# A change to a kernel

A Trainium2 kernel in Tile. Each change is traced through the code before it is run; then its result is given, and at the end why.

## The inputs

From the reference program:

~~~python
kernel_name = 'mk_recurrent_d2_jaxref_r4_2f8faf'
~~~

The reference program's inputs, by name, type and shape:

~~~text
L0_attn_x: float32 [2, 2048, 256]
L0_attn_qkv_w: float32 [256, 768]
L0_attn_qkv_b: float32 [768]
L0_attn_rq_w: float32 [256, 64]
L0_attn_rq_b: float32 [64]
L0_attn_rkv_w: float32 [256, 128]
L0_attn_rkv_b: float32 [128]
L0_attn_rout_w: float32 [64, 256]
L0_attn_rout_b: float32 [256]
L0_attn_out_w: float32 [256, 256]
L0_attn_out_b: float32 [256]
L0_attn_gl_w: float32 [16, 1]
L0_attn_gr_w: float32 [16, 1]
L0_ffn_Wr: float32 [8, 256]
L0_ffn_W1: float32 [8, 256, 1024]
L0_ffn_b1: float32 [8, 1024]
L0_ffn_Wo: float32 [1024, 256]
L0_ffn_bo: float32 [256]
L0_ffn_gamma: float32 [256]
L0_ffn_beta: float32 [256]
L1_attn_ln1_g: float32 [256]
L1_attn_ln1_b: float32 [256]
L1_attn_w_qkv: float32 [256, 768]
L1_attn_b_qkv: float32 [768]
L1_attn_w_out: float32 [256, 256]
L1_attn_b_out: float32 [256]
L1_attn_ln2_g: float32 [256]
L1_attn_ln2_b: float32 [256]
L1_attn_w1: float32 [256, 1024]
L1_attn_b1: float32 [1024]
L1_attn_w2: float32 [1024, 256]
L1_attn_b2: float32 [256]
L1_ffn_wqkv: float32 [2, 256, 1536]
L1_ffn_q_scale: float32 [2, 64]
L1_ffn_k_scale: float32 [2, 64]
L1_ffn_wo: float32 [2, 512, 256]
L1_ffn_ln_g: float32 [2, 256]
L1_ffn_ln_b: float32 [2, 256]
L1_ffn_w1: float32 [2, 256, 1364]
L1_ffn_b1: float32 [2, 1364]
L1_ffn_w2: float32 [2, 682, 256]
L1_ffn_b2: float32 [2, 256]
~~~

## The kernel

This version passes the check below. Parts that the changes do not touch are left out, as marked.

~~~python
from contextlib import ExitStack
import concourse.bass as bass
import concourse.tile as tile
from concourse import mybir
from concourse._compat import with_exitstack
F32 = mybir.dt.float32
AF = mybir.ActivationFunctionType
ALU = mybir.AluOpType
AX = mybir.AxisListType
P = 128
B, S, D = 2, 2048, 256
NT = B * S // P
TPB = S // P
GT = 4
GW = GT * P
NG = NT // GT
GPB = NG // B
E, FF = 8, 1024
I32 = mybir.dt.int32
FT = NT + E - 1
DH, INNER, HID = 64, 512, 682
HC = 6
BIG = 1e30
CAP = 1e29
@with_exitstack
def kernel_body(ctx: ExitStack, tc: tile.TileContext, io: dict, col: dict):
    nc = tc.nc
    ordered = {e.engine for e in (nc.tensor, nc.vector, nc.scalar, nc.gpsimd)}
    PS = bass.MemoryType.PSUM
    def sb(pool, shape, tag, bufs=None):
        kw = {} if bufs is None else {"bufs": bufs}
        return pool.tile(list(shape), F32, name=tag, tag=tag, **kw)
    const = ctx.enter_context(tc.tile_pool(name="const", bufs=1, side="left"))
    ps = ctx.enter_context(tc.tile_pool(name="ps", bufs=2, space=PS))
    def bank(tag):
        return ps.tile([P, 512], F32, name=tag, tag=tag, bufs=4 if tag == "s" else 2)
# ... lines 37 to 44 left out
    def cc(name, i=0, p=P):
        return cols[0:p, col[name] + i : col[name] + i + 1]
    rmem = ctx.enter_context(tc.tile_pool(name="rmem", bufs=1, space=bass.MemoryType.DRAM))
    rows_r, rows_s = (
        rmem.tile([B * S, D], F32, name=n).rearrange("(n p) d -> p n d", p=P) for n in ("rows_r", "rows_s")
    )
    ysort = rmem.tile([FT * P, D], F32, name="ysort")
    ati = const.tile([P, NT], I32, name="ati", tag="ati")
    def copy(i, out, in_):
        if i % 2:
            nc.scalar.copy(out, in_)
        else:
            nc.vector.tensor_copy(out, in_)
    def bc(ap, axis, shape):
        return ap.unsqueeze(axis).to_broadcast(list(shape))
    def ln_moments(pool, mv, i, pieces):
        st = sb(pool, [P, 2, 6], "ln_st", 2)
        for j, piece in enumerate(pieces):
            nc.vector.bn_stats(st[:, j, :], piece)
        nc.vector.bn_aggr(mv[:, i, :], st[:, 0 : len(pieces), :].rearrange("p a b -> p (a b)"))
    def ln_rsqrt(rs, mv, eps):
        n = mv.shape[1]
        nc.gpsimd.tensor_scalar(rs, mv[:, :, 1], eps, 1.0, ALU.add, ALU.mult)
        nc.gpsimd.tensor_tensor(rs, rs, nhalf[:, 0:n], ALU.pow)
    def normalize(out, in_, mv, rs, i):
        nc.vector.tensor_scalar(out, in_, mv[:, i, 0:1], rs[:, i : i + 1], ALU.subtract, ALU.mult)
    def in_turn(*lanes):
        order = []
        for i, (a, b, lane) in enumerate(lanes):
            total, at = sum(w for w, _ in lane), 0.0
            for w, do in lane:
                order.append((a + (b - a) * (at + w / 2) / total, i, len(order), do))
                at += w
        for _, _, _, do in sorted(order, key=lambda x: x[:3]):
            do()
    def soften(pr, sc, mask, mn):
        nc.vector.tensor_tensor_reduce(pr, sc, mask, 1.0, CAP, ALU.add, ALU.min, mn)
# ... lines 82 to 126 left out
    def collect16(pts, strips, acc, blk, nk, vs):
        for k in range(nk):
            for v in range(2):
                for pt, s in zip(pts, strips):
                    nc.tensor.matmul(
                        acc[v][32 * s : 32 * s + 32, blk, :],
                        lhsT=vs[k][64 * v : 64 * v + 64, 32 * s : 32 * s + 32],
                        rhs=pt[64 * v : 64 * v + 64, k, :],
                        start=(k == 0),
                        stop=(k == nk - 1),
                    )
    def sums():
        return [bank("acc").rearrange("p (b q) -> p b q", q=P) for _ in range(2)]
    def sums_out(pool, acc):
        aT = sb(pool, [P, 2, 2, P], "aT", 2)
        for v in range(2):
            copy(v, aT[:, v, :, :], acc[v][:, 0:2, :])
        return aT
# ... lines 145 to 159 left out
    def project_q(hT, w, q, bq, c):
        mm = bank("s")
        for k in range(2):
            nc.tensor.matmul(mm, lhsT=w[:, k, c * P : (c + 1) * P], rhs=hT[:, k, :], start=(k == 0), stop=(k == 1))
        m3 = mm.rearrange("p (b q) -> p b q", q=64)
        be, bo = bq
        nc.scalar.activation(q[:, c, :, 0, :], m3, AF.Identity, bias=be[:, c : c + 1], scale=cc("even"))
        nc.vector.tensor_scalar(q[:, c, :, 1, :], m3, cc("odd"), bo[:, c : c + 1], ALU.mult, ALU.add)
    def project_k(hT, w, kT, bk, c):
        mm = bank("s")
        for k in range(2):
            nc.tensor.matmul(
                mm, lhsT=w[:, k, D + c * P : D + (c + 1) * P], rhs=hT[:, k, :], start=(k == 0), stop=(k == 1)
            )
        if c:
            nc.scalar.activation(kT[:, c, P:], mm, AF.Identity, bias=cc(bk, c))
        else:
            nc.vector.tensor_scalar(kT[:, c, P:], mm, cc(bk, c), None, ALU.add)
    def project_v(pool, hT, w, bv, t):
# ... lines 179 to 192 left out
    def masked_biases(pool, name):
        be = sb(pool, [P, 2], "bqe", 1)
        bo = sb(pool, [P, 2], "bqo", 1)
        b = cols[:, col[name] : col[name] + 2]
        nc.vector.tensor_scalar(be, b, cc("even"), None, ALU.mult)
        nc.vector.tensor_scalar(bo, b, cc("odd"), None, ALU.mult)
        return be, bo
    def turned_out(pool, o):
        tp = bank("tp")
        for b in range(2):
            nc.tensor.transpose(tp[:, b * P : (b + 1) * P], o[:, b, :], ident)
        oT = sb(pool, [P, 2, 2, 64], "oT")
        nc.scalar.copy(oT.rearrange("p e b q -> p b e q"), tp[:, 0 : 2 * P].rearrange("p (b e q) -> p b e q", b=2, e=2))
        return oT
    def times_out(oT, w):
        mm = bank("s")[:, 0:D]
        for e in range(2):
            nc.tensor.matmul(
                mm, lhsT=oT[:, e, :, :].rearrange("p b q -> p (b q)"), rhs=w[:, e, :], start=(e == 0), stop=(e == 1)
            )
        return mm
    def load_halves(pool, name):
        n = io[name].shape[-1]
        t = sb(pool, [P, n], name, 1)
        for h in range(2):
            nc.sync.dma_start(t[64 * h : 64 * h + 64, :], io[name][h : h + 1, :].to_broadcast([64, n]))
        return t
    def load_rows(pool, name):
        t = sb(pool, [P, io[name].shape[-1]], name, 1)
        nc.sync.dma_start(t, io[name].to_broadcast([P, io[name].shape[-1]]))
        return t
    xin = io["L0_attn_x"].rearrange("b (n p) d -> p (b n) d", p=P)
    with ExitStack() as l0_ctx, tc.manual_schedule(engines=ordered):
        def pool(name, bufs, side, ctx=l0_ctx):
            return ctx.enter_context(tc.tile_pool(name=name, bufs=bufs, side=side))
        dram = l0_ctx.enter_context(tc.tile_pool(name="dram", bufs=1, space=bass.MemoryType.DRAM))
# ... lines 229 to 231 left out
        exi = l0.tile([P, FT], I32, name="exi", tag="exi")
        xsort = dram.tile([FT * P, D], F32, name="xsort")
# ... lines 234 to 259 left out
        before = cst_a[:, 520:648]
# ... lines 261 to 273 left out
        nc.vector.tensor_scalar(brq[:, 0:1], cc("a_brq", p=64), cc("even", p=64), None, ALU.mult)
        nc.vector.tensor_scalar(brq[:, 1:2], cc("a_brq", p=64), cc("odd", p=64), None, ALU.mult)
        def prep(g):
            d = {}
# ... lines 278 to 280 left out
            def moments(t):
                if not t:
                    d["mv"] = sb(xp, [P, GT, 2], "ln_mv", 3)
                    d["rs"] = sb(xp, [P, GT], "ln_rs", 3)
                ln_moments(xp, d["mv"], t, [xg[:, t, :]])
            def turn(c):
                tp = bank("tp")
                for t in range(GT):
                    nc.tensor.transpose(tp[:, t * P : (t + 1) * P], xg[:, t, c * P : (c + 1) * P], ident)
                copy(c, xT[:, c, :], tp)
# ... lines 291 to 315 left out
            def two(shape, tag):
                return [sb(xp, shape, f"{tag}{i}") for i in range(2)]
            def ranks():
                ones = sb(xp, [P, P], "ones")
                nc.vector.memset(ones, 1.0)
                d["rank"] = sb(xp, [P, NT, E], "rank")
                d["total"] = sb(xp, [P, NT, E], "total")
                for name, m in (("rank", before), ("total", ones)):
                    mm = bank("s")[:, 0 : NT * E]
                    nc.tensor.matmul(mm, lhsT=m, rhs=flat, start=True, stop=True)
                    nc.vector.tensor_copy(d[name].rearrange("p t e -> p (t e)"), mm)
# ... lines 327 to 355 left out
            def places_of():
                row = d["row"]
                nc.vector.tensor_tensor(row, d["upto"], d["total"], ALU.subtract)
                nc.vector.tensor_tensor(row, row, d["rank"], ALU.add)
                nc.vector.tensor_tensor(row, row, bc(d["first"], 1, [P, NT, E]), ALU.add)
                nc.vector.tensor_tensor(row, row, oh, ALU.mult)
                at = sb(xp, [P, NT], "at")
                nc.vector.tensor_reduce(at, row, AX.X, ALU.add)
                nc.vector.tensor_copy(ati, at)
            def experts_of():
                past = sb(xp, [P, FT, E], "past")
                nc.vector.tensor_tensor(past, bc(places, 2, [P, FT, E]), bc(d["end"], 1, [P, FT, E]), ALU.is_ge)
                ex = sb(xp, [P, FT], "ex")
                nc.vector.tensor_reduce(ex, past, AX.X, ALU.add)
                nc.vector.tensor_scalar(ex, ex, float(E - 1), None, ALU.min)
                nc.vector.tensor_copy(exi, ex)
            return [(1, ranks), (1, running), (1, ends), (1, places_of), (1, experts_of)]
        def send(t):
            nc.gpsimd.indirect_dma_start(
                xsort, bass.IndirectOffsetOnAxis(ap=ati[:, t : t + 1], axis=0), xn[:, t, :], None
            )
        pm = []
        sorted_tiles = {}
        def open_experts():
            x_ctx.close()
            pm.append(pool("pm", 1, "right"))
        def expert_load(i):
            e = nc.sync.value_load(exi[0:1, i : i + 1], min_val=0, max_val=E - 1)
            d = sorted_tiles[i] = {}
            d["w"] = sb(pm[0], [P, 2 * FF + FF // P], "w1", 3)
            nc.sync.dma_start(d["w"], io["W1b"][bass.ds(e, 1), :, :].rearrange("o p n -> p (o n)"))
            d["xs"] = sb(pm[0], [P, D], "xs", 3)
            nc.sync.dma_start(d["xs"], xsort[i * P : (i + 1) * P, :])
        def expert(i):
# ... lines 390 to 421 left out
            def second(half):
                if not half:
                    d["mm"] = bank("s")
                mm, n = d["mm"], FF // P // 2
# ... lines 426 to 436 left out
            def end():
                y = d["y"]
                normalize(y, y, d["mv"], d["rs"], 0)
                nc.gpsimd.tensor_tensor(y, y, gamma, ALU.mult)
                nc.gpsimd.tensor_tensor(y, y, beta, ALU.add)
                nc.sync.dma_start(ysort[i * P : (i + 1) * P, :], y)
# ... lines 443 to 459 left out
        def head(g):
            d = groups[g] = {}
            gi = g % GPB
            nl = 16 * gi
            xT = xTa[:, :, g * GW : (g + 1) * GW]
            def begin():
                d["q"] = sb(pa, [P, 2, 2 * GT, 2, 64], "q")
                d["kT"] = sb(pa, [P, 2, P + GW], "kT")
                d["rq"] = sb(pa, [64, 2 * GT, 2, 64], "rq")
                d["pooled"] = sb(pa, [P, 2, 64], "pooled")
                d["rk"] = sb(pa, [64, 64], "rk")
                d["rv"] = sb(pa, [P, 32], "rv")
                if gi:
                    nc.gpsimd.tensor_copy(d["kT"][:, :, 0:P], groups[g - 1]["kT"][:, :, GW:])
                    nc.gpsimd.tensor_copy(d["pooled"], groups[g - 1]["pooled"])
                    nc.gpsimd.tensor_copy(d["rk"], groups[g - 1]["rk"])
                else:
                    nc.gpsimd.memset(d["pooled"], 0.0)
                    nc.gpsimd.memset(d["rk"], 0.0)
            def pool_tokens():
                nc.vector.tensor_reduce(
                    d["pooled"][:, :, nl : nl + 16], xT.rearrange("p k (l w) -> p k l w", w=32), AX.X, ALU.add
                )
            def latent_queries():
                mm = bank("s")
                for k in range(2):
                    nc.tensor.matmul(mm[0:64, :], lhsT=rqw[:, k, :], rhs=xT[:, k, :], start=(k == 0), stop=(k == 1))
                m3 = mm[0:64, :].rearrange("p (b q) -> p b q", q=64)
                rq = d["rq"]
                nc.scalar.activation(rq[:, :, 0, :], m3, AF.Identity, bias=brq[:, 0:1], scale=cc("even", p=64))
                nc.vector.tensor_scalar(rq[:, :, 1, :], m3, cc("odd", p=64), brq[:, 1:2], ALU.mult, ALU.add)
            def latent_keys():
                mm = bank("s")
                pooled = d["pooled"]
                for k in range(2):
                    nc.tensor.matmul(
                        mm[0:64, 0:16],
                        lhsT=rkvw[:, k, 0:64],
                        rhs=pooled[:, k, nl : nl + 16],
                        start=(k == 0),
                        stop=(k == 1),
                    )
                nc.scalar.activation(
                    d["rk"][:, nl : nl + 16], mm[0:64, 0:16], AF.Identity, bias=cc("a_brk", p=64), scale=1.0 / 32
                )
                mm = bank("s")
                for v in range(2):
                    for k in range(2):
                        nc.tensor.matmul(
                            mm[64 * v : 64 * v + 64, 0:32],
                            lhsT=pooled[:, k, :],
                            rhs=rkvw[:, k, 64 + 32 * v : 96 + 32 * v],
                            start=(k == 0),
                            stop=(k == 1),
                        )
                nc.vector.scalar_tensor_tensor(d["rv"], mm[:, 0:32], 1.0 / 32, brv, ALU.mult, ALU.add)
            lane = [(0.5, begin), (0.5, pool_tokens)]
            lane += [(1, lambda c=c: project_q(xT, wqkv, d["q"], (bqe, bqo), c)) for c in range(2)]
            lane += [(1, lambda c=c: project_k(xT, wqkv, d["kT"], "a_bk", c)) for c in range(2)]
            return lane + [(1, latent_queries), (1, latent_keys)]
        def project_values(n):
            g, t = n // GT, n % GT
            values[n] = project_v(pa, xTa[:, :, g * GW : (g + 1) * GW], wqkv, bv, t)
# ... lines 523 to 549 left out
        def scale_latent(n):
            pr, zl = scores["latent", n]
            nc.vector.tensor_scalar(zl, zl, 1e-30, None, ALU.max)
            nc.vector.reciprocal(zl, zl)
            nc.vector.tensor_tensor(pr, pr, bc(zl, 3, [P, 2, 2, 64]), ALU.mult)
        def turn_latent(n):
            pr, _ = scores.pop(("latent", n))
            tp = bank("tp")
            for blk in range(2):
                nc.tensor.transpose(
                    tp[:, blk * P : (blk + 1) * P], pr[:, blk, :, :].rearrange("p v j -> p (v j)"), ident
                )
            pt = turns["latent", n] = sb(pa, [P, 2, P], "ptl", 2)
            nc.scalar.copy(pt.rearrange("p k q -> p (k q)"), tp[:, 0 : 2 * P])
# ... lines 564 to 574 left out
        def split(i):
            n, j = divmod(i, 4)
            return n, j // 2, ((0, 1), (2, 3))[j % 2], min(3, 2 * (n % TPB) + j // 2 + 1)
        def score(i):
            n, blk, strips, nk = split(i)
            if i % 4 == 0:
                zss[n] = sb(pa, [P, 2, 2, 4], "zs", 3)
            d = groups[n // GT]
            scores[i] = weigh16(pa, d["q"], d["kT"], 2 * (n % GT) + blk, nk, mask_a[blk], strips, zss[n], blk)
        def turn(i):
            turns[i] = turned(pa, scores.pop(i))
        def total(i):
            n, blk, strips, nk = split(i)
            keys = [(m, h) for m in (n - 1, n) for h in range(2)][blk : blk + 3][3 - nk :]
            collect16(turns.pop(i), strips, accs[n], blk, nk, [values[m][:, h, :] for m, h in keys])
        def latent_out(n):
            d = outs[n] = {}
            def take():
                d["latT"] = sb(pa, [64, 2, P], "latT")
                for v in range(2):
                    copy(v, d["latT"][32 * v : 32 * v + 32], accs[n][v][32 * v : 32 * v + 32, 2:4, :])
# ... lines 596 to 616 left out
            return take, spread
        def finish(n):
            d = outs[n]
            def take():
                acc = accs.pop(n)
                d["aT"] = sums_out(pa, acc)
                zs = zss[n]
                nc.vector.tensor_scalar(zs, zs, 1e-30, None, ALU.max)
                nc.vector.reciprocal(zs, zs)
            def divide():
                d["o"] = divided(pa, d["aT"], zss.pop(n))
            lo = lambda: d["o"].rearrange("p b v s d -> p (b v s) d")
            def weigh():
                d["g1"] = sb(pa, [P, 16, 16], "g1")
                nc.gpsimd.tensor_tensor(d["g1"], lo(), bc(gl, 1, [P, 16, 16]), ALU.mult)
                nc.gpsimd.tensor_tensor(d["g1"], d["g1"], d["g2"], ALU.add)
                nc.gpsimd.tensor_tensor(lo(), lo(), d["rem"], ALU.subtract)
            def gate():
                d["gate"] = sb(pa, [P, 16], "gate")
                nc.vector.tensor_reduce(d["gate"], d["g1"], AX.X, ALU.add)
                nc.scalar.activation(d["gate"], d["gate"], AF.Exp, scale=-1.0)
            def mix():
                nc.vector.tensor_scalar(d["gate"], d["gate"], 1.0, None, ALU.add)
                nc.vector.reciprocal(d["gate"], d["gate"])
                nc.vector.tensor_tensor(lo(), lo(), bc(d["gate"], 2, [P, 16, 16]), ALU.mult)
                nc.gpsimd.tensor_tensor(lo(), lo(), d["rem"], ALU.add)
            def back():
                d["oT"] = turned_out(pa, d["o"].rearrange("p b v s d -> p b (v s d)"))
            def out():
                s = sb(pa, [P, D], "s")
                nc.vector.tensor_tensor(s, times_out(d["oT"], outw), bout, ALU.add)
                nc.sync.dma_start(rows_s[:, n, :], s)
                del outs[n]
            return [take, divide, weigh, gate, mix, back, out]
        def attention(g):
            lane = []
            none = lambda: None
            for n in range(GT * g, GT * (g + 1)):
                take, divide, weigh, gate, mix, back, out = finish(n - 1) if n else [none] * 7
                take_latent, spread = latent_out(n)
                ahead = [none] * 4
                if n + 1 < NT:
                    ahead = [lambda f=f, n=n: f(n + 1) for f in (weigh_latent, scale_latent, turn_latent, project_values)]
                among = [
                    [[take], [divide, lambda n=n: total_latent(n)], [weigh]],
                    [[take_latent], [gate], []],
                    [[mix, spread], [ahead[0]], [back]],
                    [[ahead[3], ahead[1]], [out], [ahead[2]]],
                ]
                for j in range(4):
                    i = 4 * n + j
                    lane += [(1, lambda i=i: turn(i))] + [(0.3, f) for f in among[j][0]]
                    if i + 1 < 4 * NT:
                        lane.append((1, lambda i=i: score(i + 1)))
                    lane += [(0.3, f) for f in among[j][1]] + [(1, lambda i=i: total(i))]
                    lane += [(0.3, f) for f in among[j][2]]
            return lane
        in_turn((0, 1, prep(0)), (0.5, 1.5, prep(1)), (0.9, 1.8, head(0)))
        project_values(0)
        weigh_latent(0)
        score(0)
        scale_latent(0)
        turn_latent(0)
# ... lines 680 to 683 left out
        for g in range(NG):
            lanes = [(0, 1, attention(g))]
            if g < NG - 1:
                lanes.append((0.05, 0.75, head(g + 1)))
            if g == 0:
                lanes += [(0.3 * k, 0.3 * k + 0.35, prep(2 + k)) for k in range(3)]
            if g == 1:
                lanes += [(0.16 * k, 0.16 * k + 0.25, prep(5 + k)) for k in range(3)]
                lanes += [(0.6, 0.68, route()), (0.7, 1, sends[0:11])]
            if g == 2:
                lanes.append((0, 0.56, sends[11:]))
                lanes.append((0.57, 0.62, [(1, open_experts)] + [(1, lambda i=i: expert_load(i)) for i in range(2)]))
            share, due = [], weight * shares[g]
            while flow and (due > 0 or g == NG - 1):
                due -= flow[0][0]
                share.append(flow.pop(0))
            if share:
                lanes.append((1 - shares[g] if g == 2 else 0, shares[g] if g == NG - 1 else 1, share))
            in_turn(*lanes)
        for step in finish(NT - 1):
            step()
    wd = ctx.enter_context(tc.tile_pool(name="wd", bufs=1, side="left"))
    gres = ctx.enter_context(tc.tile_pool(name="gres", bufs=1, side="right"))
    G = sb(gres, [P, NT, D], "G")
    with tc.tile_pool(name="pd", bufs=2, side="left") as pd, tc.manual_schedule(engines=ordered):
        NR, NM = 2 * NG, 2 * NT
        wqkv, wo, w1, w2 = {}, {}, {}, {}
        def load_wqkv(l):
            wqkv[l] = sb(wd, [P, 2, 3 * INNER], "d_wqkv")
            nc.sync.dma_start(wqkv[l], io["L1_ffn_wqkv"][l].rearrange("(k p) n -> p k n", p=P))
        def load_wo(l):
            wo[l] = sb(wd, [P, INNER // P, D], "d_wo")
            nc.sync.dma_start(wo[l], io["d_wo"][l].rearrange("(k p) n -> p k n", p=P))
        def load_w12(l):
            w1[l] = sb(wd, [P, 2, 2, HC * P], "d_w1")
            nc.sync.dma_start(
                w1[l].rearrange("p k a n -> p k (a n)"), io["d_w1"][l].rearrange("(k p) n -> p k n", p=P)
            )
            w2[l] = sb(wd, [P, HC, D], "d_w2")
            nc.sync.dma_start(w2[l], io["d_w2"][l].rearrange("(k p) n -> p k n", p=P))
# ... lines 724 to 737 left out
        def head64(u):
            return slice(64 * u, 64 * u + 64)
# ... lines 740 to 782 left out
        def group(r):
            return slice((r % NG) * GT, (r % NG) * GT + GT)
        def shifted_rows(what, r):
            if (what, r) not in shifted:
                xs = shifted[what, r] = sb(pd, [P, GT, P], what)
                if r % GPB == 0:
                    nc.gpsimd.memset(xs[0:1, 0, :], 0.0)
            return shifted[what, r]
        def shift(what, r, x, t0=0, nt=GT):
            xs, h = shifted_rows(what, r), x[:, :, P:D]
            b = t0 + nt
            c = min(b, GT - 1)
            nc.sync.dma_start(xs[1:113, t0:b, :], h[0:112, t0:b, :])
            nc.sync.dma_start(xs[113:128, t0:b, :], h[112:127, t0:b, :])
            if t0 < c:
                nc.sync.dma_start(xs[0:1, t0 + 1 : c + 1, :], h[127:128, t0:c, :])
            if b == GT and r % GPB < GPB - 1:
                nc.sync.dma_start(shifted_rows(what, r + 1)[0:1, 0, :], h[127:128, GT - 1, :])
        def head(r):
            x = G[:, group(r), :]
            lane = []
            if r < NG:
                d = {}
                def fetch():
                    d["mv"] = sb(pd, [P, GT, 2], "h_mv", 2)
                    d["rs"] = sb(pd, [P, GT], "h_rs", 2)
                    nc.sync.dma_start(x, xin[:, group(r), :])
                    d["sg"] = sb(pd, [P, GT, D], "sg", 1)
                    nc.sync.dma_start(d["sg"], rows_s[:, group(r), :])
                    d["yg"] = sb(pd, [P, GT, D], "yg", 1)
                def gather(t):
                    n = r * GT + t
                    nc.gpsimd.indirect_dma_start(
                        d["yg"][:, t, :], None, ysort, bass.IndirectOffsetOnAxis(ap=ati[:, n : n + 1], axis=0)
                    )
                def residual(t):
                    nc.gpsimd.tensor_tensor(d["sg"][:, t, :], d["sg"][:, t, :], d["yg"][:, t, :], ALU.mult)
                    nc.vector.tensor_tensor(x[:, t, :], x[:, t, :], d["sg"][:, t, :], ALU.add)
                    ln_moments(pd, d["mv"], t, [x[:, t, :]])
                lane.append((0.1, fetch))
                lane += [(0.3, lambda t=t: gather(t)) for t in range(GT)]
                lane.append((3, lambda: None))
                lane.append((1, lambda: nc.scalar.activation(d["yg"], d["yg"], AF.Silu)))
                lane += [(1, lambda t=t: residual(t)) for t in range(GT)]
                lane.append((0.1, lambda: nc.sync.dma_start(rows_r[:, group(r), :], x)))
                lane.append((1, lambda: ln_rsqrt(d["rs"], d["mv"], 1e-5)))
                lane.append((2, lambda: None))
                for t in range(GT):
                    lane.append((1, lambda t=t: normalize(x[:, t, :], x[:, t, :], d["mv"], d["rs"], t)))
            lane.append((0.1, lambda: shift("xs_a", r, x)))
            def turn(c):
                if r not in heads:
                    heads[r] = sb(pd, [P, 2, GW], "hT")
                tp = bank("tp")
                for t in range(GT):
                    nc.tensor.transpose(
                        tp[:, t * P : (t + 1) * P], shifted["xs_a", r][:, t, :] if c else x[:, t, 0:P], ident
                    )
                copy(c, heads[r][:, c, :], tp)
            return lane + [(1, lambda: turn(0)), (2, lambda: None), (1, lambda: turn(1))]
        def turn_tile(m, j):
            if m < 0 or f"{j}T" in tiles[m]:
                return
            d = tiles[m]
            if j:
                dst = d["1T"] = sb(pd, [P, 4, 2 * P], "kT", 3)
                if m % TPB:
                    nc.gpsimd.tensor_copy(dst[:, :, 0:P], tiles[m - 1]["1T"][:, :, P:])
                dst = dst[:, :, P:]
            else:
                dst = d["0T"] = sb(pd, [P, 4, P], "qT", 3)
            tp = bank("tp")
            for c in range(4):
                nc.tensor.transpose(
                    tp[:, c * P : (c + 1) * P],
                    d["sq"][:, j, 2 * c : 2 * c + 2, :].rearrange("p h d -> p (h d)"),
                    ident,
                )
            copy(j, dst, tp.rearrange("p (c q) -> p c q", c=4))
        def prepare(m):
            l, r, t = m // NT, m // GT, m % GT
            d = tiles[m] = {}
            def begin():
                d["tab"] = tab = sb(pd, [P, 4, 2, 32], "tab")
                nc.gpsimd.tensor_tensor(tab, bc(base[:, m % TPB, :, :], 2, [P, 4, 2, 32]), rw[:, l], ALU.mult)
                d["qk"] = sb(pd, [P, 2, 8, DH], "scr", 5)
            def project(j):
                mm = bank("s")
                for k in range(2):
                    nc.tensor.matmul(
                        mm,
                        lhsT=heads[r][:, k, t * P : (t + 1) * P],
                        rhs=wqkv[l][:, k, j * INNER : (j + 1) * INNER],
                        start=(k == 0),
                        stop=(k == 1),
                    )
                copy(j + 1, d["qk"][:, j, :, :], mm.rearrange("p (h d) -> p h d", h=8))
            def values():
                v = d["v"] = sb(pd, [P, 2, 4, DH + 1], "v", 4)
                nc.gpsimd.memset(v[:, :, :, DH : DH + 1], 1.0)
                mm = bank("s").rearrange("p (b n) -> p b n", b=2)
                for b in range(2):
                    for k in range(2):
                        for w in range(2):
                            nc.tensor.matmul(
                                mm[64 * w : 64 * w + 64, b, :],
                                lhsT=heads[r][:, k, t * P + 64 * b : t * P + 64 * b + 64],
                                rhs=wqkv[l][:, k, 2 * INNER + 256 * w : 2 * INNER + 256 * w + 256],
                                start=(k == 0),
                                stop=(k == 1),
                            )
                nc.scalar.copy(v[:, :, :, 0:DH], mm.rearrange("p b (h d) -> p b h d", h=4))
            def square():
                d["sq"] = sb(pd, [P, 2, 8, DH], "scr", 5)
                nc.scalar.activation(d["sq"], d["qk"], AF.Square)
            def cross(hf):
                if not hf:
                    d["r2"] = sb(pd, [P, 2, 8, DH], "scr", 5)
                nc.gpsimd.tensor_tensor(
                    d["r2"][:, :, :, 32 * hf : 32 * hf + 32],
                    d["qk"][:, :, :, 32 - 32 * hf : 64 - 32 * hf],
                    bc(d["tab"][:, 2:4, hf, :], 2, [P, 2, 8, 32]),
                    ALU.mult,
                )
            def lengths():
                inv = d["inv"] = sb(pd, [P, 2, 8], "inv")
                nc.vector.tensor_reduce(inv, d["sq"], AX.X, ALU.add)
                nc.vector.tensor_scalar(inv, inv, 1e-24, None, ALU.max)
                nc.gpsimd.tensor_tensor(
                    inv.rearrange("p a h -> p (a h)"), inv.rearrange("p a h -> p (a h)"), nhalf, ALU.pow
                )
            def straight():
                nc.vector.tensor_tensor(
                    d["sq"],
                    d["qk"],
                    bc(d["tab"][:, 0:2, :, :].rearrange("p a h d -> p a (h d)"), 2, [P, 2, 8, DH]),
                    ALU.mult,
                )
            def join():
                nc.vector.tensor_tensor(d["sq"], d["sq"], d["r2"], ALU.add)
            def scale():
                nc.vector.tensor_tensor(d["sq"], d["sq"], bc(d["inv"], 3, [P, 2, 8, DH]), ALU.mult)
            return [
                (0.5, begin),
                (2, lambda: project(0)),
                (2, lambda: project(1)),
                (1, lambda: turn_tile(m - 1, 0)),
                (1, square),
                (1, lambda: turn_tile(m - 1, 1)),
                (1, lambda: cross(0)),
                (1, lengths),
                (2, values),
                (1, lambda: cross(1)),
                (1, straight),
                (1, join),
                (1, scale),
            ]
        def score(i):
            n, blk = i // 2, i % 2
            scores[i] = weigh64(tiles[n]["0T"], tiles[n]["1T"], blk, min(3, i % (2 * TPB) + 1))
        def turn_weights(i):
            turns[i] = turned(pd, scores.pop(i))
        def sum_block(i):
            n, blk = i // 2, i % 2
            if not blk:
                accs[n] = [
                    bank("acc")[:, 0 : 4 * (DH + 1)].rearrange("p (b u d) -> p b u d", b=2, u=2) for _ in range(2)
                ]
            keys = [(m, b) for m in (n - 1, n) for b in range(2)][blk : blk + 3][3 - min(3, i % (2 * TPB) + 1) :]
            collect64(turns.pop(i), accs[n], blk, [tiles[m]["v"][:, b, :, :] for m, b in keys])
        def divide(n):
            acc = accs.pop(n)
            rz = sb(pd, [P, 2, 2, 2], "rz")
            for w in range(2):
                nc.vector.tensor_copy(rz[:, w, :, :], acc[w][:, :, :, DH])
            nc.vector.reciprocal(rz, rz)
            o = outs[n] = sb(pd, [P, 2, 2, 2, DH], "o")
            for w in range(2):
                nc.vector.tensor_tensor(
                    o[:, :, :, w, :], acc[w][:, :, :, 0:DH], bc(rz[:, w, :, :], 3, [P, 2, 2, DH]), ALU.mult
                )
        def turn_out(n):
            o = outs[n]
            tp = bank("tp")
            for u in range(2):
                for b in range(2):
                    i = 2 * u + b
                    nc.tensor.transpose(
                        tp[:, i * P : (i + 1) * P], o[:, b, u, :, :].rearrange("p w d -> p (w d)"), ident
                    )
            oT = outs[n] = sb(pd, [P, 2, 2, 2, 64], "oT")
            for u in range(2):
                copy(
                    u,
                    oT[:, u, :, :, :].rearrange("p e b q -> p b e q"),
                    tp[:, u * 256 : (u + 1) * 256].rearrange("p (b e q) -> p b e q", b=2, e=2),
                )
        def project_tile(n):
            r, t = n // GT, n % GT
            oT = outs.pop(n)
            mm = bank("s")
            for c in range(4):
                nc.tensor.matmul(
                    mm[:, 0:D],
                    lhsT=oT[:, c // 2, c % 2, :, :].rearrange("p b q -> p (b q)"),
                    rhs=wo[n // NT][:, c, :],
                    start=(c == 0),
                    stop=(c == 3),
                )
            if r not in x1s:
                x1s[r] = sb(pd, [P, GT, D], "x1")
            nc.vector.tensor_tensor(x1s[r][:, t, :], mm[:, 0:D], G[:, n % NT, :], ALU.add)
            if n == NT - 1:
                load_wo(1)
        def finish(n):
            return [(0.5, lambda: divide(n)), (0.5, lambda: turn_out(n)), (1, lambda: project_tile(n))]
        def attention(r):
            lane = []
            for i in range(2 * GT * r, 2 * GT * (r + 1)):
                done = finish(i // 2 - 1) if i % 2 == 0 and i else []
                lane.append((1, lambda i=i: turn_weights(i)))
                lane += done[0:1]
                if i + 1 < 2 * NM:
                    lane.append((1, lambda i=i: score(i + 1)))
                lane += done[1:2]
                lane.append((1, lambda i=i: sum_block(i)))
                lane += done[2:3]
            return lane
        def forward(r, t0=0, nt=GT):
            d = {}
            l, g = r // NG, r % NG
            ts, w = range(t0, t0 + nt), nt * P
            def begin():
                d["x1"] = x1s[r]
                shift("xs_b", r, d["x1"], t0, nt)
                d["mv"] = sb(pd, [P, GT, 2], "f_mv", 2)
                d["rs"] = sb(pd, [P, GT], "f_rs", 2)
                d["h2"] = sb(pd, [P, GT, P], "h2", 1)
                d["h2T"] = sb(pd, [P, 2, GW], "h2T", 1)
            def moments(t):
                ln_moments(pd, d["mv"], t, [d["x1"][:, t, 0:P], shifted["xs_b", r][:, t, :]])
            def norm(t):
                xs = shifted["xs_b", r]
                normalize(d["h2"][:, t, :], d["x1"][:, t, 0:P], d["mv"], d["rs"], t)
                normalize(xs[:, t, :], xs[:, t, :], d["mv"], d["rs"], t)
            def turn(c):
                tp = bank("tp")
                for i, t in enumerate(ts):
                    nc.tensor.transpose(
                        tp[:, i * P : (i + 1) * P], shifted["xs_b", r][:, t, :] if c else d["h2"][:, t, :], ident
                    )
                out = d["h2T"][:, c, 0:w]
                if c:
                    nc.scalar.activation(out, tp[:, 0:w], AF.Identity, bias=cc(f"d_lb{l}", c), scale=cc(f"d_lg{l}", c))
                else:
                    nc.vector.tensor_scalar(out, tp[:, 0:w], cc(f"d_lg{l}", c), cc(f"d_lb{l}", c), ALU.mult, ALU.add)
            def widen(cs):
                if "u" not in d:
                    d["u"] = sb(pd, [P, HC, GW], "u", 1)
                for c in cs:
                    ga = []
                    for a in (1, 0):
                        mm = bank("s")[:, 0:w]
                        for k in range(2):
                            nc.tensor.matmul(
                                mm,
                                lhsT=w1[l][:, k, a, c * P : (c + 1) * P],
                                rhs=d["h2T"][:, k, 0:w],
                                start=(k == 0),
                                stop=(k == 1),
                            )
                        ga.append(mm)
                    ge = sb(pd, [P, GW], "ge")[:, 0:w]
                    nc.scalar.activation(ge, ga[0], AF.Gelu, bias=cc(f"d_b1g{l}", c))
                    nc.vector.scalar_tensor_tensor(
                        d["u"][:, c, 0:w], ga[1], cc(f"d_b1a{l}", c), ge, ALU.add, ALU.mult
                    )
            def narrow(t):
                x1, i = d["x1"][:, t, :], t - t0
                nc.gpsimd.tensor_tensor(x1, x1, rows[:, l, 0:D], ALU.add)
                mm = bank("s")
                for c in range(HC):
                    nc.tensor.matmul(
                        mm[:, 0:D],
                        lhsT=d["u"][:, c, i * P : (i + 1) * P],
                        rhs=w2[l][:, c, :],
                        start=(c == 0),
                        stop=(c == HC - 1),
                    )
                nc.vector.tensor_tensor(G[:, g * GT + t, :], mm[:, 0:D], x1, ALU.add)
            lane = [(0.1, begin), (3, lambda: None)]
            lane += [(0.7, lambda t=t: moments(t)) for t in ts]
            lane += [(1, lambda: ln_rsqrt(d["rs"][:, t0 : t0 + nt], d["mv"][:, t0 : t0 + nt, :], 1e-5))]
            lane += [(0.5, lambda: None)]
            lane += [(0.7, lambda t=t: norm(t)) for t in ts]
            lane += [(0.7, lambda c=c: turn(c)) for c in range(2)] + [(0.5, lambda: None)]
            lane += [(5, lambda: widen(range(0, 3))), (5, lambda: widen(range(3, 6)))]
            lane += [(2.5, lambda t=t: narrow(t)) for t in ts]
            if l:
                gg = G[:, g * GT + t0 : g * GT + t0 + nt, :]
                lane.append((0.5, lambda: nc.scalar.activation(gg, gg, AF.Silu)))
            if r == NG - 1:
                lane.append((0, lambda: load_w12(1)))
            return lane
        begin, *rest = head(0)
        begin[1]()
        load_rest()
        in_turn((0, 1, rest))
        in_turn((0, 1, prepare(0)), (0.8, 1.8, prepare(1)))
        score(0)
        for r in range(NR):
            lanes = [(0, 1, attention(r))]
            ahead = [prepare(m) for m in range(GT * r + 2, min(GT * r + GT + 2, NM))]
            if r == NG - 1:
                ahead.insert(2, [(0, lambda: load_wqkv(1)), (8, lambda: None)])
            if r == NR - 1:
                ahead.append([(1, lambda j=j: turn_tile(NM - 1, j)) for j in range(2)])
            lanes.append((0, 1 if r < NR - 1 else 0.5, sum(ahead, [])))
            if r < NR - 1:
                lanes.append((0, 0.45, head(r + 1)))
            if r:
                lanes.append((0.17, 1 if r < NR - 1 else 0.66, forward(r - 1)))
            if r == NR - 1:
                lanes.append((0.7, 1, forward(r, 0, 2)))
            in_turn(*lanes)
        in_turn((0, 0.5, finish(NM - 1)), (0, 1, forward(NR - 1, 2, 1)))
        in_turn((0, 1, forward(NR - 1, 3, 1)))
    cw_qkv = sb(wd, [P, 2, 3 * D], "d_wqkv")
    nc.sync.dma_start(cw_qkv, io["L1_attn_w_qkv"].rearrange("(k p) n -> p k n", p=P))
    cw_out = sb(wd, [P, 2, D], "d_wo")
    nc.sync.dma_start(cw_out, io["c_out_w"].rearrange("(k p) n -> p k n", p=P))
    w1 = sb(wd, [P, 2, 4 * D], "d_w1")
    nc.sync.dma_start(w1, io["L1_attn_w1"].rearrange("(k p) n -> p k n", p=P))
    w2 = sb(wd, [P, 8, D], "d_w2")
    nc.sync.dma_start(w2, io["L1_attn_w2"].rearrange("(k p) n -> p k n", p=P))
    with tc.tile_pool(name="pc", bufs=2, side="left") as pc, tc.manual_schedule(engines=ordered):
        rows = load_rows(pc, "rows_c")
        bout, b2 = rows[:, 0:256], rows[:, 256:512]
        bv = load_halves(pc, "halves_c")
        bq = masked_biases(pc, "c_bq")
        zero_v = sb(pc, [P, 2, P], "zero_v", 1)
        nc.vector.memset(zero_v, 0.0)
        yout = io["out"].rearrange("b (n p) d -> p (b n) d", p=P)
        groups, values, zss, accs, scores, turns, outs = {}, {}, {}, {}, {}, {}, {}
        def head(g):
            d = groups[g] = {}
            gi = g % GPB
            def fetch():
                d["rg"] = sb(pc, [P, GT, D], "rg", 3)
                nc.sync.dma_start(d["rg"], rows_r[:, g * GT : (g + 1) * GT, :])
                d["mv"] = sb(pc, [P, GT, 2], "h_mv")
                d["rs"] = sb(pc, [P, GT], "h_rs")
                d["r2"] = sb(pc, [P, GT], "h_r2")
            def scales():
                v, rs, r2 = d["mv"][:, :, 1], d["rs"], d["r2"]
                ln_rsqrt(rs, d["mv"], 1e-5)
                nc.gpsimd.tensor_tensor(r2, rs, rs, ALU.mult)
                nc.gpsimd.tensor_tensor(r2, r2, v, ALU.mult)
                nc.gpsimd.tensor_scalar(r2, r2, 1e-5, 1.0, ALU.add, ALU.mult)
                nc.gpsimd.tensor_tensor(r2, r2, nhalf[:, 0:GT], ALU.pow)
                nc.gpsimd.tensor_tensor(r2, r2, rs, ALU.mult)
            def norm(t):
                if not t:
                    d["x"] = sb(pc, [P, GT, D], "xn")
                    d["h"] = sb(pc, [P, GT, D], "h", 1)
                normalize(d["x"][:, t, :], d["rg"][:, t, :], d["mv"], d["rs"], t)
                normalize(d["h"][:, t, :], d["rg"][:, t, :], d["mv"], d["r2"], t)
                nc.gpsimd.tensor_tensor(d["x"][:, t, :], d["x"][:, t, :], bout, ALU.add)
            def turn(c):
                if not c:
                    d["hT"] = sb(pc, [P, 2, GW], "hT")
                tp = bank("tp")
                for t in range(GT):
                    nc.tensor.transpose(tp[:, t * P : (t + 1) * P], d["h"][:, t, c * P : (c + 1) * P], ident)
                affine(d["hT"][:, c, :], tp, c, "c_ln1_g", "c_ln1_b")
            def keys(c):
                if not c:
                    d["kT"] = sb(pc, [P, 2, P + GW], "kT")
                    if gi:
                        nc.gpsimd.tensor_copy(d["kT"][:, :, 64:P], groups[g - 1]["kT"][:, :, GW + 64 :])
                    else:
                        nc.gpsimd.memset(d["kT"][:, :, 64:P], 0.0)
                project_k(d["hT"], cw_qkv, d["kT"], "c_bk", c)
            def queries(c):
                if not c:
                    d["q"] = sb(pc, [P, 2, 2 * GT, 2, 64], "q")
                project_q(d["hT"], cw_qkv, d["q"], bq, c)
            lane = [(0.1, fetch), (3, lambda: None)]
            lane += [(0.7, lambda t=t: ln_moments(pc, d["mv"], t, [d["rg"][:, t, :]])) for t in range(GT)]
            lane += [(1, scales), (3, lambda: None)]
            lane += [(1, lambda t=t: norm(t)) for t in range(GT)] + [(0.5, lambda: None)]
            lane += [(1, lambda c=c: turn(c)) for c in range(2)] + [(0.5, lambda: None)]
            lane += [(2, lambda c=c: keys(c)) for c in range(2)]
            return lane + [(2, lambda c=c: queries(c)) for c in range(2)]
        def affine(out, tp, c, scale, shift):
            if c:
                nc.scalar.activation(out, tp, AF.Identity, bias=cc(shift, c), scale=cc(scale, c))
            else:
                nc.vector.tensor_scalar(out, tp, cc(scale, c), cc(shift, c), ALU.mult, ALU.add)
        def project_values(n):
            values[n] = project_v(pc, groups[n // GT]["hT"], cw_qkv, bv, n % GT)
        def score(i):
            n, strips = i // 2, ((0, 1), (2, 3))[i % 2]
            if i % 2 == 0:
                zss[n] = sb(pc, [P, 2, 2, 4], "zs", 3)
            g, zs = groups[n // GT], zss[n]
            banks = [bank("s").rearrange("p (b v n) -> p b v n", b=2, v=2) for _ in strips]
            for blk in range(2):
                bi = 2 * (n % GT) + blk
                for v in range(2):
                    for sc, st in zip(banks, strips):
                        h = slice(32 * st, 32 * st + 32)
                        nc.tensor.matmul(
                            sc[:, blk, v, :],
                            lhsT=g["q"][h, v, bi, :, :].rearrange("p e q -> p (e q)"),
                            rhs=g["kT"][h, v, 64 + 64 * bi : 192 + 64 * bi],
                            start=True,
                            stop=True,
                        )
            scores[i] = []
            for sc, st in zip(banks, strips):
                pr = sb(pc, [P, 4, 2, 64], "pr", 4)
                mn = sb(pc, [P, 2, 2], "mn", 6)
                parts = [(blk, v, pr[:, 2 * blk : 2 * blk + 2, v, :]) for blk in range(2) for v in range(2)]
                for blk, v, w in parts:
                    soften(
                        w,
                        sc[:, blk, v, :].rearrange("p (k j) -> p k j", j=64),
                        mask_c.rearrange("p (k j) -> p k j", j=64),
                        mn[:, blk, v : v + 1],
                    )
                for blk, v, w in parts:
                    nc.scalar.activation(
                        w, w, AF.Exp, bias=mn[:, blk, v : v + 1], scale=-1.0, accum_out=zs[:, v, blk, st : st + 1]
                    )
                scores[i].append(pr)
        def total(i):
            n, strips = i // 2, ((0, 1), (2, 3))[i % 2]
            if i % 2 == 0:
                accs[n] = sums()
            acc, pts = accs[n], turns.pop(i)
            before_v = values[n - 1] if n % TPB else zero_v
            vs = [(before_v, 1), (values[n], 0), (values[n], 1)]
            for blk in range(2):
                for k in range(2):
                    vt, h = vs[blk + k]
                    for v in range(2):
                        for pt, st in zip(pts, strips):
                            nc.tensor.matmul(
                                acc[v][32 * st : 32 * st + 32, blk, :],
                                lhsT=vt[64 * v : 64 * v + 64, h, 32 * st : 32 * st + 32],
                                rhs=pt[64 * v : 64 * v + 64, 2 * blk + k, :],
                                start=(k == 0),
                                stop=(k == 1),
                            )
        def finish(n):
            d = {}
            g, t = n // GT, n % GT
            def take():
                nc.vector.reciprocal(zss[n], zss[n])
                d["aT"] = sums_out(pc, accs.pop(n))
            def divide():
                d["o"] = divided(pc, d["aT"], zss.pop(n))
            def back():
                d["oT"] = turned_out(pc, d["o"].rearrange("p b v s d -> p b (v s d)"))
            def out():
                if not t:
                    groups[g]["y"] = sb(pc, [P, GT, D], "y")
                nc.vector.tensor_tensor(
                    groups[g]["y"][:, t, :], times_out(d["oT"], cw_out), groups[g]["x"][:, t, :], ALU.add
                )
            return [take, divide, back, out]
        def attention(g):
            lane = []
            none = lambda: None
            for n in range(GT * g, GT * (g + 1)):
                take, divide, back, out = finish(n - 1) if n else [none] * 4
                ahead = (lambda n=n: project_values(n + 1)) if n + 1 < NT else none
                for i, among in ((2 * n, (take, divide, back)), (2 * n + 1, (out, ahead, none))):
                    def turn(i=i):
                        turns[i] = turned(pc, scores.pop(i))
                    lane += [(2, turn), (0.3, among[0])]
                    if i + 1 < 2 * NT:
                        lane.append((2, lambda i=i: score(i + 1)))
                    lane += [(0.3, among[1]), (2, lambda i=i: total(i)), (0.3, among[2])]
            return lane
        def forward(g, t0=0, nt=GT):
            d = {}
            ts = range(t0, t0 + nt)
            w = nt * P
            def moments(t):
                if t == t0:
                    d["mv"] = sb(pc, [P, GT, 2], "f_mv")
                    d["rs"] = sb(pc, [P, GT], "f_rs")
                ln_moments(pc, d["mv"], t, [groups[g]["y"][:, t, :]])
            def norm(t):
                if t == t0:
                    d["h2"] = sb(pc, [P, GT, D], "h2", 1)
                y = groups[g]["y"][:, t, :]
                normalize(d["h2"][:, t, :], y, d["mv"], d["rs"], t)
                nc.gpsimd.tensor_tensor(y, y, b2, ALU.add)
            def turn(c):
                if not c:
                    d["h2T"] = sb(pc, [P, 2, GW], "h2T", 1)
                tp = bank("tp")
                for i, t in enumerate(ts):
                    nc.tensor.transpose(tp[:, i * P : (i + 1) * P], d["h2"][:, t, c * P : (c + 1) * P], ident)
                affine(d["h2T"][:, c, 0:w], tp[:, 0:w], c, "c_ln2_g", "c_ln2_b")
            def widen(cs):
                if not cs[0]:
                    d["m"] = sb(pc, [P, 8, GW], "m1", 1)
                for c in cs:
                    mm = bank("s")[:, 0:w]
                    for k in range(2):
                        nc.tensor.matmul(
                            mm,
                            lhsT=w1[:, k, c * P : (c + 1) * P],
                            rhs=d["h2T"][:, k, 0:w],
                            start=(k == 0),
                            stop=(k == 1),
                        )
                    nc.scalar.activation(d["m"][:, c, 0:w], mm, AF.Gelu, bias=cc("c_b1", c))
            def narrow(t):
                mm = bank("s")[:, 0:D]
                i = t - t0
                for c in range(8):
                    nc.tensor.matmul(
                        mm, lhsT=d["m"][:, c, i * P : (i + 1) * P], rhs=w2[:, c, :], start=(c == 0), stop=(c == 7)
                    )
                out = groups[g]["y"][:, t, :]
                nc.vector.tensor_tensor(out, mm, out, ALU.add)
                nc.gpsimd.tensor_tensor(out, out, G[:, g * GT + t, :], ALU.mult)
                nc.gpsimd.tensor_tensor(out, out, groups[g]["rg"][:, t, :], ALU.add)
                nc.sync.dma_start(yout[:, g * GT + t, :], out)
            lane = [(0.7, lambda t=t: moments(t)) for t in ts]
            lane += [(0.5, lambda: ln_rsqrt(d["rs"][:, t0 : t0 + nt], d["mv"][:, t0 : t0 + nt, :], 1e-5))]
            lane += [(1, lambda: None)]
            lane += [(0.7, lambda t=t: norm(t)) for t in ts] + [(0.3, lambda: None)]
            lane += [(0.7, lambda c=c: turn(c)) for c in range(2)] + [(0.7, lambda: None)]
            lane += [(3.4, lambda c=c: widen((c, c + 1))) for c in range(0, 8, 2)]
            return lane + [(3.4, lambda t=t: narrow(t)) for t in ts]
        in_turn((0, 1, head(0)))
        project_values(0)
        score(0)
        for g in range(NG):
            lanes = [(0, 1, attention(g))]
            if g < NG - 1:
                lanes.append((0.17, 0.9, head(g + 1)))
            if g:
                lanes.append((0.2, 1 if g < NG - 1 else 0.68, forward(g - 1)))
            if g == NG - 1:
                lanes.append((0.73, 1, forward(g, 0, 2)))
            in_turn(*lanes)
        in_turn((0, 0.6, [(1, step) for step in finish(NT - 1)]), (0, 1, forward(NG - 1, 2, 1)))
        in_turn((0, 1, forward(NG - 1, 3, 1)))
def _constants():
    import numpy as np
# ... lines 1340 to 1362 left out
_DIRECT = [
# ... lines 1364 to 1367 left out
def _layout(a):
# ... lines 1369 to 1383 left out
    def add(name, v):
        v = np.asarray(v, np.float32).reshape(-1)
        n = -(-v.size // P)
        c = np.zeros(n * P, np.float32)
        c[: v.size] = v
        col[name] = sum(p.shape[1] for p in parts)
        parts.append(c.reshape(n, P).T)
    odd = (np.arange(P) % 32) // 16
    add("even", np.where(odd == 0, -0.25, 0.0))
    add("odd", np.where(odd == 1, -0.25, 0.0))
    add("a_bq", a["L0_attn_qkv_b"][:D])
    add("a_bk", a["L0_attn_qkv_b"][D : 2 * D])
# ... lines 1396 to 1407 left out
    def row(*vs):
        return np.concatenate([np.asarray(v).reshape(-1) for v in vs])[None, :]
    def even_odd(m):
        return m.reshape(2, 4, 2, 16, -1).transpose(2, 0, 1, 3, 4).reshape(2, P, -1)
# ... lines 1412 to 1434 left out
def kernel(**inputs):
# ... lines 1436 to 1440 left out
    io = {
        n: nc.dram_tensor(f"in_{n}_dram", v.shape, mybir.dt.from_np(v.dtype), kind="ExternalInput").ap()
        for n, v in arrays.items()
    }
    io["out"] = nc.dram_tensor("out_dram", (B, S, D), F32, kind="ExternalOutput").ap()
# ... lines 1446 to 1450 left out
~~~

## The check

Each version is built for the chip and then run in the instruction-level simulator with its race detector on. The run must end, and the outputs must be finite and agree with the reference within bounds. A version can fail by a data race, a semaphore race, a deadlock, NaN or inf, wrong values, a read of memory that it has not written, or a refusal by the build. The simulator fills memory that was never written with NaN and refuses most reads of bytes that still belong to an earlier tile. Tile gives a tile its slot at its first write; tiles of one tag take their slots in the order in which the code first writes them, while other ready work may be reordered; a deadlock over slots is found when the kernel is built.

## Change 1, to the kernel above

~~~diff
--- before.py
+++ after.py
@@ -999,14 +999,18 @@
         def attention(r):
             lane = []
             for i in range(2 * GT * r, 2 * GT * (r + 1)):
-                done = finish(i // 2 - 1) if i % 2 == 0 and i else []
-                lane.append((1, lambda i=i: turn_weights(i)))
-                lane += done[0:1]
-                if i + 1 < 2 * NM:
-                    lane.append((1, lambda i=i: score(i + 1)))
-                lane += done[1:2]
-                lane.append((1, lambda i=i: sum_block(i)))
-                lane += done[2:3]
+                n, odd = i // 2 - 1, i % 2
+                def small(i=i, n=n, odd=odd):
+                    if n >= 0 and not odd:
+                        divide(n)
+                    if i + 1 < 2 * NM:
+                        score(i + 1)
+                    sum_block(i)
+                lane += [(1, lambda i=i: turn_weights(i)), (1, lambda: None), (1.5, small)]
+                if n >= 0:
+                    lane.append((1, lambda n=n: project_tile(n)) if odd else (0.5, lambda n=n: None))
+                    if not odd:
+                        lane.append((0.5, lambda n=n: turn_out(n)))
             return lane
         def forward(r, t0=0, nt=GT):
             d = {}
~~~

### Trace

1. The diff has one hunk, in `attention(r)` of the middle layer.
 - `done = finish(i // 2 - 1)` for even `i` is replaced by `n, odd = i // 2 - 1, i % 2`.
 - `divide(n)`, `score(i + 1)` and `sum_block(i)` are packed into one step `small` of weight 1.5, preceded by an empty step of weight 1.
 - `turn_out(n)` moves behind `sum_block(i)`, still at even `i`.
 - `project_tile(n)` moves from even `i` to the following odd `i`.
 - Tags touched, among others: PSUM "acc", "s", "tp"; SBUF "rz", "o", "oT", "x1". No semaphore, shape or operand is written anew. The lane weights change, and `in_turn` merges by them.

2. Index coverage. i=0,1: n=-1, nothing is finished. i=2: `divide(0)`, `turn_out(0)`. i=3: n=0, odd, `project_tile(0)`. A middle trip, i=64: n=31, `divide(31)`; i=65: `project_tile(31)`, which still goes through `r, t = n // GT, n % GT` to x1 tile 7, t=3. Last trip, i=127: n=62, `project_tile(62)`. Tile 63 is left to `finish(NM - 1)`, whose definition stays. Every n is divided, turned and projected once, in that order. The closures bind `i`, `n` and `odd` by default arguments, so late binding does no harm.

3. Do the "acc" banks run out? `bank("acc")` has 2 buffers, and `sum_block` takes both at even i. In `small`, `divide(n)` reads and pops `accs[n]` before `sum_block(i)` asks for the next pair. At i=2 the two banks of tile 0 are last read by `divide(0)`, ahead of the first matmul into tile 1's banks. The order that frees the slots is kept.

4. Does score run ahead of its weights or operands? `turn_weights(i)` still comes before `score(i + 1)`, and `sum_block(i)` pops `turns[i]` afterwards. `score(i+1)` reads `tiles[n]["0T"]` from the `prepare` lane. The bodies of `weigh64`, `turned` and `collect64` are left out, but their calling order is unchanged. At i=2, for instance, `turn_weights(2)` precedes `score(3)`, which precedes `sum_block(2)`.

5. "o" and "oT" have the pool default of 2 buffers. `o` of tile n is read by `turn_out(n)` within the same even i, and `oT` by `project_tile(n)` at the next odd i, before `turn_out(n+1)`. At most one `oT` is pending. `load_wo(1)` follows `project_tile(31)`, the last reader of `wo[0]`. That closes these tags.

6. The delay of `project_tile` crosses a group boundary: the last tile of group r-1 is n=4r-1. Formerly it was projected at i=8r; now at i=8r+1. The other lane that consumes `x1s[r-1]` is `lanes.append((0.17, 1 if r < NR - 1 else 0.66, forward(r - 1)))`. Question: does `forward(r-1)`'s `begin` still come after the projection of t=3?

7. Old positions for r=1. An even trip has weights 1+0.5+1+0.5+1+1 = 5, an odd trip 3, so eight trips total 32. `project_tile(3)` has its centre at 4.5/32 = 0.141, ahead of 0.17.

8. New positions for r=1. Each trip has 1+1+1.5 = 3.5, plus 0.5+0.5 at even i or 1 at odd i, so 4.5 per trip and 36 in total. `project_tile(3)` sits in the second trip: start 4.5+3.5 = 8, centre 8.5, position 8.5/36 = 0.236.

9. `forward(0)` has weights 0.1, 3, 4 x 0.7, 1, 0.5, 4 x 0.7, 2 x 0.7, 0.5, 5+5, 4 x 2.5, in total 32.1. `begin` has its centre at 0.05, so its position is 0.17 + 0.83 x 0.05/32.1 = 0.171. `in_turn` calls steps sorted by position, so `begin` is traced before `project_tile(3)`: 0.171 against 0.236. The margin that held at 0.141 has gone.

10. What does `begin` do at that point? `d["x1"] = x1s[r]` with r=0: the entry exists, since `project_tile(0)` at i=3 made it, and tiles 1 and 2 were written at i=5 and i=7. So Python raises no KeyError. Next, `shift("xs_b", r, d["x1"], t0, nt)` with t0=0, nt=4 gives b=4, c=3, and issues
 `nc.sync.dma_start(xs[1:113, t0:b, :], h[0:112, t0:b, :])`
 and the same for rows 112 to 127. These cover h[:, 0:4, :], that is columns 128 to 255 of x1 at t=3.

11. Who writes x1[:, 3, :] before that? The sole first writer is `nc.vector.tensor_tensor(x1s[r][:, t, :], mm[:, 0:D], G[:, n % NT, :], ALU.add)` with n=3, traced later. Tile derives dependencies from accesses in traced order, so the later write only waits for the DMA read (write after read). No wait holds the DMA back for t=3.

12. Does another line fill those bytes? `narrow` adds `rows[:, l, 0:D]` to x1 only later. The tile is the first of tag "x1" in this pool, so its t=3 part holds either bytes of an earlier tile of the previous phase or memory never written. The read is therefore of bytes that this tile does not yet own by a write. A further DMA, `h[127:128, GT - 1, :]` into `shifted_rows(what, r + 1)`, reads t=3 too, since r % GPB = 0 < GPB - 1.

13. Could the empty step of weight 3 after `begin` help? It delays only the steps after `begin`: `moments(0)` is at 0.17 + 0.83 x 3.45/32.1 = 0.259, after 0.236. `moments(3)` thus has its x1 operand, but the shifted copy was fetched before, and no line repeats the shift.

14. Other places of the same kind. At r=15, `forward(r, 0, 2)` starts at 0.7, and needs tiles 60 and 61. `project_tile(61)` is at i=125, local trip 5: 22.5+3.5+0.5 = 26.5, and 26.5/36 = 0.736. Its `begin` comes too early as well, formerly 20.5/32 = 0.641. `forward(15, 2, 1)` comes after the loop, when tile 62 has been projected. These are met later than r=1.

15. Ranking. The read in step 10 is fixed by trace order, so it is certain on every schedule and is the first such read, at r=1. It is no race, because the later write is ordered behind the read; the build has no illegal operand or exhausted slot to refuse. Were the read let through, NaN or wrong values would follow, but the unwritten read itself is met first. The forecast is a stop at the shift DMA on x1[:, 3, 128:256].

Verdict before the run: it reads memory that it has not written, or goes out of bounds (chance of passing: 3 in 100).

### Result

The version read memory that it had not written, or went out of bounds.

~~~text
RuntimeError: Attempt to read data for sbuf tensor x1_12500 (id: 1795) accessed memory that's potentially conflicting with
  - w1_10780 (line 32, id: 1547)
~~~

## Trying a fix

Steps 6 to 12 found this: `begin` at 0.171 shifts from x1_12500 before `project_tile(3)` at 0.236, so the read meets bytes of w1_10780, an earlier expert-weight tile. Step 14 is the twin. Both forward lanes must start behind the delayed projections; moving them keeps the delay.

~~~diff
--- before.py
+++ after.py
@@ -1106,7 +1106,7 @@
                 lanes.append((0, 0.45, head(r + 1)))
             if r:
-                lanes.append((0.17, 1 if r < NR - 1 else 0.66, forward(r - 1)))
+                lanes.append((0.25, 1 if r < NR - 1 else 0.66, forward(r - 1)))
             if r == NR - 1:
-                lanes.append((0.7, 1, forward(r, 0, 2)))
+                lanes.append((0.75, 1, forward(r, 0, 2)))
             in_turn(*lanes)
         in_turn((0, 0.5, finish(NM - 1)), (0, 1, forward(NR - 1, 2, 1)))
~~~

`begin` now lies past 0.25, behind `project_tile` of the group's last tile at 0.236; in the last round it lies past 0.75, behind `project_tile(61)` at 0.736. Both lanes keep their ends, so single-buffer `h2`, `h2T` and `u` still pass from one lane to the next in order. Keys stay ahead too: 0.863 against `score` at 0.951. The left-out bodies of `turned` and `collect64` are the remaining, small risk. Chance of passing: 91 in 100.

The patched version passed the check.

The run confirms that the later starts, 0.25 and 0.75, clear the build and the check; the patched version was not run on a chip. The patch cures the fault: each `begin` now follows the projections that it reads, and the delayed `project_tile` stays. It gives up some room for interleaving, as both forward lanes keep their ends. Neither of the two changed lines was tested alone. The printed code shows no further place to mend.

## Why change 1 failed

The deciding rule is Tile's: in straight code, of the writes to the bytes that it reads, a read waits only for those traced before it. By the check's text, most reads of bytes that still belong to an earlier tile are refused. Before the change, the lane weights put the projection at 0.141, ahead of the start 0.17. A chip would be harmed: by the code, `xs_b` would keep stale values at t=3, since no later line repeats the shift. That is not run.

The trace in hindsight. The cause is the one forecast. Steps 8 to 11 decided it.

Step 14 has a false number: "formerly 20.5/32 = 0.641". In the old lane the trip at i=127 appends no `score`, so it weighs 2 and the total is 31; the place is 20.5/31 = 0.661. It still lies before 0.7, so the finding of step 14 stands. Step 10 says of its two DMAs "These cover h[:, 0:4, :]", which is one row too many: they read rows 0 to 126 of `h`, by `h[0:112, ...]` and `h[112:127, ...]`, and row 127 is read only by the two DMAs of `shift` that fill row 0. The finding for t=3 stands.

The second fault of step 14 was not met by a run of its own, since the first read stopped the failing version. The patched version starts that lane at 0.75, behind `project_tile(61)` at 0.736. The result settles the doubt of step 12: the bytes belonged to an earlier tile. Step 4 leaves the bodies of `weigh64`, `turned` and `collect64` open, and nothing in the verdict rests on them.

To carry over. When a change moves a producer step or alters lane weights in an `in_turn` merge, recompute the position of each producer against every lane that reads what it writes, in every round, including the last, whose lanes differ.
